# A change to a kernel

A Trainium2 kernel in raw Bass. Each change is traced through the code before it is run; then its result is given, and at the end why.

## The inputs

From the reference program:

~~~python
kernel_name = 'mk_vit_tower_d1_tok_img768_r4_ff21cc'
~~~

The reference program's inputs, by name, type and shape:

~~~text
x: float32 [32, 3, 96, 96]
L0_tok_ln_weight: float32 [3840]
L0_tok_ln_bias: float32 [3840]
L0_tok_proj_weight: float32 [192, 3840]
L0_tok_proj_bias: float32 [192]
L0_attn_time_decay: float32 [192]
L0_attn_time_first: float32 [192]
L0_attn_mix_k: float32 [192]
L0_attn_mix_v: float32 [192]
L0_attn_mix_r: float32 [192]
L0_attn_Wk: float32 [192, 192]
L0_attn_Wv: float32 [192, 192]
L0_attn_Wr: float32 [192, 192]
L0_attn_Wo: float32 [192, 192]
L0_ffn_gate_weight: float32 [16, 192]
L0_ffn_Wg: float32 [16, 768, 192]
L0_ffn_Wu: float32 [16, 768, 192]
L0_ffn_Wd: float32 [16, 192, 768]
L0_ffn_Ws_g: float32 [384, 192]
L0_ffn_Ws_u: float32 [384, 192]
L0_ffn_Ws_d: float32 [192, 384]
~~~

## The kernel

This version passes the check below. Parts that the changes do not touch are left out, as marked.

~~~python
import concourse.bass as bass
from concourse import mybir
from contextlib import ExitStack
B, CH, HW, PATCH = 32, 3, 96, 16
SEG = (HW // PATCH) ** 2
T = B * SEG
C = 192
CB = C - 128
PD = PATCH * PATCH * 5 * CH
WIN = CH * ((PATCH + 2) ** 2 - 4)
KC = 120
NJ = WIN // KC
NT = T // 128
# ... lines 14 to 16 left out
E, TOPK = 16, 2
CAP = -(-T // E * TOPK)
HC = CAP // 2
F = 4 * C
# ... lines 21 to 28 stand in the diff
def vit_tower_kernel(nc, xwin, wshift, kconst, proj_b, chan, wattn, gate_t, wshared, wexp, out):
    fp32 = mybir.dt.float32
    f16 = mybir.dt.float16
    bf16 = mybir.dt.bfloat16
    i32 = mybir.dt.int32
# ... lines 34 to 37 left out
    ds = bass.ds
    ctx = ExitStack()
    with ctx:
        def sb(name, shape, dt=fp32):
# ... lines 42 to 54 stand in the diff
        pbr = sb("pbr", [1, C])
        csum = sb("csum", [128, 2, C])
        st = sb("st", [128, 8, NT])
        nmu, ex2, musq, rstd0, rstd1, rstd2, half = (st[:, k, :] for k in range(7))
# ... lines 59 to 74 stand in the diff
            return R[:, k * SL:k * SL + n]
        xt, dx = flat(R2, 0), flat(R2, 1)
        xm = [flat(R2, 2 + m) for m in range(3)]
        kp, wp, mm, cc, aa, bb, vv, bv, er = (slot(R1, k) for k in range(9))
        num, den, e1, e2, nn = (slot(R2, k) for k in range(5))
        tt = cc
# ... lines 81 to 90 stand in the diff
            o[0] += n
            return a if dt is None else a.bitcast(dt)
        sc = carve(CAP)
# ... lines 94 to 108 left out
        B1 = R1[0:HC, o[0]:o[0] + 2304].bitcast(f16).rearrange("p (g q) -> p g q", g=16)
        o[0] += 2304
# ... lines 111 to 127 stand in the diff
        bits = sb("bits", [128, 31], i32)
        bitf = sb("bitf", [128, 31])
        cnt = sb("cnt", [128, 2], bf16)
        same = sb("same", [128, 128], bf16)
        before = sb("before", [128, 128], bf16)
# ... lines 133 to 139 left out
        idx = sb("idx", [HC, 2 * E], u32)
        ps = ctx.enter_context(nc.psum_tensor("ps", [128, 8, 512], fp32))
        s_kc = sem("s_kc")
        s_xw = [sem(f"s_xw{j}") for j in range(NJ)]
        s_ws = [sem(f"s_ws{j}") for j in range(NJ)]
        s_pb = sem("s_pb")
# ... lines 146 to 153 stand in the diff
        s_wc = sem("s_wc")
        s_xq = sem("s_xq")
# ... lines 156 to 159 left out
        s_rs = [sem(f"s_rs{k}") for k in range(3)]
        s_pl = sem("s_pl")
        s_xn = [sem(f"s_xn{k}") for k in range(2)]
        s_tp = [sem(f"s_tp{k}") for k in range(2)]
        s_xt = [sem(f"s_xt{k}") for k in range(2)]
        s_mix = sem("s_mix")
# ... lines 166 to 172 left out
        s_y = sem("s_y")
        s_at = sem("s_at")
        s_gz = sem("s_gz")
        s_sl = sem("s_sl")
        s_es = sem("s_es")
        s_st = sem("s_st")
        s_est = sem("s_est")
        s_row = sem("s_row")
        s_rowd = sem("s_rowd")
# ... lines 182 to 186 left out
        s_ssg = sem("s_ssg")
        s_sh = sem("s_sh")
        s_dn = sem("s_dn")
# ... lines 190 to 196 stand in the diff
        s_eu = sem("s_eu")
        s_sg = sem("s_sg")
        s_h = sem("s_h")
        s_ed = sem("s_ed")
# ... lines 201 to 206 stand in the diff
        def _(sp):
            sp.dma_start(KCN[:], kconst).then_inc(s_kc, 16)
            for j in range(NJ):
                sp.dma_start(Ws[:, j], wshift[:, j]).then_inc(s_ws[j], 16)
                sp.dma_start(Xs[:, j], xwin[:, j]).then_inc(s_xw[j], 16)
            sp.dma_start(pbr[:], proj_b).then_inc(s_pb, 16)
# ... lines 213 to 232 stand in the diff
            g.memset(half, -0.5)
            g.memset(ones[:], 1.0).then_inc(s_ones, 1)
            g.memset(ident[:], 1.0).then_inc(s_pl, 1)
# ... lines 236 to 238 left out
            g.memset(GZ[:], 0.0).then_inc(s_pl, 1)
            pool.wait_ge(s_pl, 5)
            g.affine_select(out=ident[:], in_=ident[:], compare_op=ALU.is_equal, fill=0.0, base=0,
                            pattern=[[-1, 128]], channel_multiplier=1).then_inc(s_const, 1)
# ... lines 243 to 248 left out
            pool.wait_ge(s_pl, 7)
            g.affine_select(out=samef[:, 1, :], in_=samef[:, 0, :], compare_op=ALU.is_gt, fill=0.0, base=0,
# ... lines 251 to 256 stand in the diff
            pool.wait_ge(s_pl, 9)
            g.affine_select(out=emask[:], in_=emask[:], compare_op=ALU.is_ge, fill=0.0, base=7,
                            pattern=[[8, E]], channel_multiplier=-1).then_inc(s_const, 1)
# ... lines 260 to 262 left out
            g.affine_select(out=rmask[:], in_=rmask[:], compare_op=ALU.is_ge, fill=0.0, base=3,
                            pattern=[[8, E], [4, 2]], channel_multiplier=-1).then_inc(s_const, 1)
            g.iota(iota8[:], pattern=[[1, 8]], base=0, channel_multiplier=0,
                   allow_small_or_imprecise_dtypes=True)
            g.iota(iota18[:], pattern=[[1, 18]], base=1, channel_multiplier=0,
# ... lines 268 to 277 stand in the diff
                g.tensor_scalar(r, v, LN_EPS, None, ALU.add).then_inc(s_pl, 1)
                pool.wait_ge(s_pl, 11 + k)
                g.tensor_tensor(r, r, half, ALU.pow).then_inc(s_rs[k], 1)
# ... lines 281 to 291 stand in the diff
                    pool.wait_ge(s_add[0], e * 16)
                    pool.wait_ge(s_add[1], e * 16)
# ... lines 294 to 306 stand in the diff
        def _(act):
            a = nc.scalar
            for j in range(NJ):
# ... lines 310 to 314 left out
            a.activation(wdec[:], chn[:, :, 3], ACT.Exp).then_inc(s_w, 1)
            act.wait_ge(s_tp[0], 1)
# ... lines 317 to 322 left out
            a.copy(xt[64:128, T + 448:T + HT], ps[0:64, 5, 0:128]).then_inc(s_xt[0], 1)
            act.wait_ge(s_pad, 1)
            for n in range(18):
# ... lines 326 to 332 left out
                else:
                    i = a.activation(er[:, 8 * q:8 * q + 8, 1:SEG + 1], src, ACT.Exp, scale=-1.0)
                i.then_inc(s_ev, 1)
            for part, (s0, s1) in enumerate(((0, SA), (SA, NS))):
# ... lines 337 to 382 stand in the diff
            dve.wait_ge(s_kc, 16)
            v.tensor_copy(Wc[:, :, C], KCN[:, :, 10])
            for j in range(NJ):
                dve.wait_ge(s_ws[j], 16)
                v.tensor_scalar(Wc[:, j, 0:C], Ws[:, j, 0, :], KCN[:, j, 0:1], None, ALU.mult).then_inc(s_acc, 1)
                for s in range(1, 5):
                    dve.wait_ge(s_acc, 4 * j + s)
                    v.scalar_tensor_tensor(Wc[:, j, 0:C], Ws[:, j, s, :], KCN[:, j, s:s + 1], Wc[:, j, 0:C],
                                           ALU.mult, ALU.add).then_inc(s_acc if s < 4 else s_wc, 1)
            for b in range(31):
                v.memset(bits[:, b:b + 1], 1 << (29 - b) if b < 30 else 0)
            last = None
            for b in range(31):
                last = v.memset(bitf[:, b:b + 1], float(1 << (29 - b)) if b < 30 else 0.0)
# ... lines 397 to 416 left out
            def stats(n0, k):
                for i in range(NT):
                    dve.wait_ge(s_b, n0 - NT + i + 1)
                    v.bn_stats(bst[:, i, :], h[:, i, :]).then_inc(s_b, 1)
                for i in range(NT):
                    dve.wait_ge(s_b, n0 + i + 1)
                    last = v.bn_aggr(bag[:, i, :], bst[:, i, :])
                last.then_inc(s_var[k], 1)
            def normalise(k, r):
                dve.wait_ge(s_rs[k], 1)
                dve.wait_ge(s_var[k], 1)
                for i in range(NT):
                    last = v.tensor_scalar(xn[:, i, 0:C], h[:, i, :], bag[:, i, 0:1], r[:, i:i + 1],
                                           ALU.subtract, ALU.mult)
# ... lines 431 to 436 stand in the diff
            v.memset(mm[:, :, 0], NEG)
# ... lines 438 to 441 left out
            for q, (s0, s1) in enumerate(((0, SA), (SA, NS))):
# ... lines 443 to 452 stand in the diff
                                           ALU.mult, ALU.add).then_inc(s_mix, 1)
# ... lines 454 to 460 left out
            for q, (s0, s1) in enumerate(((0, SA), (SA, NS))):
# ... lines 462 to 496 left out
                v.tensor_tensor(yv[:, s0:s1, :], cur(nn), cur(e1), ALU.mult).then_inc(s_y, 1)
            for i in range(NT):
                dve.wait_ge(s_at, min(NT, i // 2 * 2 + 2))
# ... lines 500 to 506 stand in the diff
                ins.then_inc(s_r, 1)
                dve.wait_ge(s_r, r[0])
            dve.wait_ge(s_es, 1)
# ... lines 510 to 514 left out
            def decide(b):
                dve.wait_ge(s_tot, b + 1)
# ... lines 517 to 542 stand in the diff
                        count()
# ... lines 544 to 584 left out
            v.tensor_tensor(A1, A0, ids[:].unsqueeze(2).to_broadcast([HC, 16, 128]), ALU.mult).then_inc(s_cnt, 1)
            dve.wait_ge(s_const, 1)
            v.tensor_reduce(amask[:], ident[:].rearrange("p (q a) -> p a q", a=4), AX.X, ALU.add)
            dve.wait_ge(s_rp, 4)
            rs(v.tensor_tensor(Ld.rearrange("p (e b) -> p e b", e=E), ps[:, 6, 0:E * 18].rearrange("p (e b) -> p e b", e=E),
                               emask[:].unsqueeze(2).to_broadcast([128, E, 18]), ALU.mult))
            rs(v.tensor_reduce(L1, Ld.rearrange("p (e b) -> p b e", e=E), AX.X, ALU.add))
            v.tensor_tensor(Lr.rearrange("p (a b) -> p a b", a=4), L1.unsqueeze(1).to_broadcast([128, 4, 18]),
# ... lines 593 to 618 stand in the diff
            pe.wait_ge(s_kc, 16)
            pe.wait_ge(s_ones, 1)
            for j in range(NJ):
# ... lines 622 to 634 left out
                for i in range(NT):
                    last = t.matmul(ps[:, 6, i:i + 1], Xq[:, j % 2, 128 * i:128 * i + 128], Wc[:, j, C:C + 1],
                                    start=(j == 0 and i == 0), stop=(j == NJ - 1), skip_group_check=True)
                last.then_inc(s_sq, 1)
# ... lines 639 to 659 stand in the diff
                    t.matmul(o_, WA[:, m, 0:128], xm[m][:, 288 * q:288 * q + 288], start=True, stop=False)
                    t.matmul(o_, WA[64 * hf:64 * hf + 64, 4 + m, 0:128],
                             xm[m][64 * hf:64 * hf + 64, T + 288 * (q % 2):T + 288 * (q % 2) + 288],
                             start=False, stop=True).then_inc(s_proj, 1)
                else:
                    for hf in range(2):
                        o_ = ps[64 * hf:64 * hf + 64, n % 8, 0:288]
                        c = HT * hf + 288 * (q - 4)
                        t.matmul(o_, WA[:, m, 128:C], xm[m][:, c:c + 288], start=True, stop=False)
                        last = t.matmul(o_, WA[64 * hf:64 * hf + 64, 4 + m, 128:C],
                                        xm[m][64 * hf:64 * hf + 64, T + 288 * (q - 4):T + 288 * (q - 4) + 288],
                                        start=False, stop=True)
                    last.then_inc(s_proj, 1)
            pe.wait_ge(s_ev, 18)
            pe.wait_ge(s_y, 2)
            for i in range(NT):
# ... lines 676 to 680 left out
                for p0, p1, k0, c0 in pieces:
# ... lines 682 to 703 stand in the diff
            b = 0
            for n in range(3):
                for m in range(FSM):
                    c = FSM * n + m
                    if c >= 2:
# ... lines 709 to 718 stand in the diff
                            last.then_inc(s_gu, 1)
                            total(b + 1)
                    b += 2
                pe.wait_ge(s_sh, FSM * (n + 1))
                for i in range(3):
                    ti = 3 * n + i
# ... lines 725 to 732 stand in the diff
            for b in range(b, 30):
# ... lines 734 to 740 left out
            for d, x in enumerate((af, bf)):
                for hh in range(2):
                    last = t.transpose(ps[0:HC, 6, 256 * d + 128 * hh:256 * d + 128 * hh + 128],
                                       x[:, HC * hh:HC * hh + HC], ident[:])
            last.then_inc(s_rp, 1)
            pe.wait_ge(s_cnt, 34)
            for g_ in range(16):
                last = t.matmul(ps[:, 6, 0:E * 18], A1[:, g_, :], B1[:, g_, :], start=(g_ == 0), stop=(g_ == 15))
            last.then_inc(s_rp, 1)
            pe.wait_ge(s_cnt, 35)
# ... lines 751 to 792 stand in the diff
    from concourse import mybir as _mybir
# ... lines 794 to 826 left out
    def ffn(g, u, d):
        g, u, d = (_np.swapaxes(x, -1, -2) for x in (g, u, d))
        d = d.reshape(d.shape[:-2] + (-1, 128, C))
        d = _np.swapaxes(d, -3, -2).reshape(d.shape[:-3] + (128, -1))
        low = _np.concatenate([g[..., 128:, :], u[..., 128:, :]], axis=-2)
        return _np.concatenate([g[..., :128, :], u[..., :128, :], low, d], axis=-1)
    wshared = ffn(*(src["L0_ffn_Ws_" + k] for k in "gud"))
    wexp = ffn(*(src["L0_ffn_W" + k] for k in "gud"))
    given = {"xwin": xwin, "wshift": wshift, "kconst": kconst, "proj_b": src["L0_tok_proj_bias"][None, :],
             "chan": chan, "wattn": wattn, "gate_t": gate_t, "wshared": wshared, "wexp": wexp}
# ... lines 837 to 846 left out
~~~

## The check

Each version is built for the chip and then run in the instruction-level simulator with its race detector on. The run must end, and the outputs must be finite and agree with the reference within bounds. A version can fail by a data race, a semaphore race, a deadlock, NaN or inf, wrong values, a read of memory that it has not written, or a refusal by the build. The simulator fills memory that was never written with NaN and refuses most reads of bytes that still belong to an earlier tile.

## Change 1, to the kernel above

~~~diff
--- before.py
+++ after.py
@@ -21,8 +21,12 @@
 FM = F // 128
 FS = F * 2 // 4
 FSM = FS // 128
-XR = C + E
-WE = 2 * F + F + FM * C
+XSC = 256.0
+WSC = 2048.0
+XH = 4 * 128 + 2 * E
+FD = FM * C
+WE = 2 * F + F + FD
+WX = 2 * (2 * F + FD) + 2 * F
 RING = 4
 LN_EPS = 1e-5
 NEG = -1e38
@@ -42,13 +46,12 @@
             return ctx.enter_context(nc.sbuf_tensor(name, shape, dt))
         def sem(name):
             return ctx.enter_context(nc.semaphore(name))
-        xrows = nc.dram_tensor("xrows", (T, XR), fp32).ap()
+        xrows = nc.dram_tensor("xrows", (T, XH), f16).ap()
         SL = NS * (SEG + 1)
         R1 = sb("R1", [128, NJ * T + NJ * 5 * C])
         R2 = sb("R2", [128, 5 * SL])
         Xs = R1[0:KC, 0:NJ * T].rearrange("p (j t) -> p j t", j=NJ)
         Ws = R1[0:KC, NJ * T:NJ * T + NJ * 5 * C].rearrange("p (j s c) -> p j s c", j=NJ, s=5)
-        Wc = sb("Wc", [KC, NJ, C + 1])
         Xq = R2[0:KC, 0:2 * T].rearrange("p (b t) -> p b t", b=2)
         KCN = sb("KCN", [KC, NJ, 11])
         ones = sb("ones", [128, 128])
@@ -59,16 +62,22 @@
         bst = sb("bst", [128, NT, 6])
         bag = sb("bag", [128, NT, 2])
         h = sb("h", [128, NT, C])
-        xn = sb("xn", [128, NT, XR])
+        xn = sb("xn", [128, NT, C])
+        XW = sb("XW", [128, NT * XH // 2])
+        Wc = XW[0:KC, 0:NJ * (C + 1)].rearrange("p (j c) -> p j c", j=NJ)
+        xr = XW[:].bitcast(f16).rearrange("p (i c) -> p i c", i=NT)
         ident = sb("ident", [128, 128])
+        ident16 = sb("ident16", [128, 128], f16)
         chn = sb("chn", [128, 2, 5])
         mix1 = sb("mix1", [128, 2, 3])
         wdec = sb("wdec", [128, 2])
         WA = sb("WA", [128, 8, C])
         WG = sb("WG", [128, 2, E])
-        GZ = sb("GZ", [128, 2, 8, 128])
-        WS = sb("WS", [128, 3 * FS + FSM * C])
-        ring = sb("ring", [128, RING, WE])
+        GZ = sb("GZ", [128, 3, 8, 128], f16)
+        WGs = sb("WGs", [128, 2, E])
+        WGh = sb("WGh", [128, 3, E], f16)
+        WS = sb("WS", [128, 2 * (2 * FS + FSM * C) + 2 * FS], f16)
+        ring = sb("ring", [128, RING, WX], f16)
         def slot(R, k):
             return R[:, k * SL:(k + 1) * SL].rearrange("p (s t) -> p s t", s=NS)
         def flat(R, k, n=NS * SEG):
@@ -81,10 +90,11 @@
         yy = flat(R1, 0)
         yA, yB = yy[:, 0:T], yy[:, T:T + HT]
         yv = yy.rearrange("p (s t) -> p s t", s=NS)
-        xt2 = R2[:, 0:2 * T].rearrange("p (k t) -> p k t", k=2)
+        xt2 = R2[:, 0:2 * T].bitcast(f16).rearrange("p (k t) -> p k t", k=4)
         o_fs = 2 * T
         sgs = R2[:, o_fs:o_fs + FSM * 384].rearrange("p (m t) -> p m t", m=FSM)
-        hsT = R2[:, o_fs + FSM * 384:o_fs + 2 * FSM * 384].rearrange("p (m t) -> p m t", m=FSM)
+        hsf = R2[:, o_fs + FSM * 384:o_fs + 2 * FSM * 384].rearrange("p (m t) -> p m t", m=FSM)
+        hsT = R2[:, o_fs + 2 * FSM * 384:o_fs + 3 * FSM * 384].bitcast(f16).rearrange("p (x m t) -> p x m t", x=2, m=FSM)
         o = [0]
         def carve(n, dt=None):
             a = R1[:, o[0]:o[0] + n]
@@ -111,17 +121,21 @@
         Ld = carve(E * 18)
         L1 = carve(18)
         Lr = carve(HC)
-        xg = R1[0:HC, o[0]:o[0] + 2 * 2 * XR].rearrange("p (b h c) -> p b h c", b=2, h=2)
-        o[0] += 4 * XR
-        xgT = R1[:, o[0]:o[0] + 4 * CAP].rearrange("p (b k t) -> p b k t", b=2, k=2)
-        o[0] += 4 * CAP
-        sg = R1[:, o[0]:o[0] + 2 * FM * CAP].rearrange("p (b m t) -> p b m t", b=2, m=FM)
-        o[0] += 2 * FM * CAP
-        hT = R1[:, o[0]:o[0] + 2 * FM * CAP].rearrange("p (b m t) -> p b m t", b=2, m=FM)
-        o[0] += 2 * FM * CAP
+        o_ex = o[0]
         yo = R1[0:HC, o[0]:o[0] + 4 * C].rearrange("p (b h c) -> p b h c", b=2, h=2)
         o[0] += 4 * C
+        xg = R1[0:HC, o[0]:o[0] + 4 * XH].bitcast(f16).rearrange("p (b h c) -> p b h c", b=4, h=2)
+        o[0] += 4 * XH
+        xgT = R1[:, o[0]:o[0] + 4 * CAP].bitcast(f16).rearrange("p (b k t) -> p b k t", b=2, k=4)
+        o[0] += 4 * CAP
+        raw = R1[:, o[0]:o[0] + 2 * WE].rearrange("p (b w) -> p b w", b=2)
+        o[0] += 2 * WE
         assert o[0] <= NJ * T + NJ * 5 * C
+        o_hot = 2 * T + 3 * FSM * 384
+        sg = R2[:, o_hot:o_hot + FM * CAP].rearrange("p (m t) -> p m t", m=FM)
+        hf = R2[:, o_hot + FM * CAP:o_hot + 2 * FM * CAP].rearrange("p (m t) -> p m t", m=FM)
+        hT = R2[:, 0:2 * FM * CAP].bitcast(f16).rearrange("p (b x m t) -> p b x m t", b=2, x=2, m=FM)
+        assert o_hot + 2 * FM * CAP <= 5 * SL
         small = sb("small", [128, 40])
         cand = sb("cand", [128, 1], i32)
         flip = sb("flip", [128, 1], i32)
@@ -146,8 +160,18 @@
         s_ch = sem("s_ch")
         s_wa = sem("s_wa")
         s_wg = sem("s_wg")
-        s_wsh = sem("s_wsh")
-        s_ring = [sem(f"s_ring{k}") for k in range(RING)]
+        s_raw = [sem(f"s_raw{k}") for k in range(2)]
+        s_shi = sem("s_shi")
+        s_slo = sem("s_slo")
+        s_whi = sem("s_whi")
+        s_wlo = sem("s_wlo")
+        s_xhi = sem("s_xhi")
+        s_xlo = sem("s_xlo")
+        s_gwh = sem("s_gwh")
+        s_hs = sem("s_hs")
+        s_hhi = sem("s_hhi")
+        s_hf = sem("s_hf")
+        s_hhi_s = sem("s_hhi_s")
         s_const = sem("s_const")
         s_ones = sem("s_ones")
         s_acc = sem("s_acc")
@@ -190,7 +214,7 @@
         s_ysh = sem("s_ysh")
         s_yd = sem("s_yd")
         s_idx = sem("s_idx")
-        s_xg = [sem(f"s_xg{k}") for k in range(2)]
+        s_xg = [sem(f"s_xg{k}") for k in range(4)]
         s_xgt = sem("s_xgt")
         s_xgs = sem("s_xgs")
         s_eg = sem("s_eg")
@@ -201,6 +225,19 @@
         s_yo = sem("s_yo")
         s_add = [sem(f"s_add{k}") for k in range(2)]
         block = ctx.enter_context(nc.Block())
+        scores = xr[:, :, 512:XH].bitcast(fp32)
+        def split_hi(a, w, to, f, d):
+            n = 2 * f + d
+            a.activation(to[:, 0:n], w[:, 0:n], ACT.Copy, scale=WSC)
+            a.activation(to[0:64, 2 * n:2 * n + f], w[0:64, n:n + f], ACT.Copy, scale=WSC)
+            return a.activation(to[64:128, 2 * n + f:2 * n + 2 * f], w[64:128, n:n + f], ACT.Copy, scale=WSC)
+        def split_lo(v, w, to, f, d):
+            n = 2 * f + d
+            v.scalar_tensor_tensor(to[:, n:2 * n], w[:, 0:n], WSC, to[:, 0:n], ALU.mult, ALU.subtract)
+            v.scalar_tensor_tensor(to[64:128, 2 * n:2 * n + f], w[0:64, n:n + f], WSC, to[0:64, 2 * n:2 * n + f],
+                                   ALU.mult, ALU.subtract)
+            return v.scalar_tensor_tensor(to[0:64, 2 * n + f:2 * n + 2 * f], w[64:128, n:n + f], WSC,
+                                          to[64:128, 2 * n + f:2 * n + 2 * f], ALU.mult, ALU.subtract)
         def tokcol(i):
             return i // 2, 256 * (i % 2)
         @block.sync
@@ -213,20 +250,22 @@
             sp.dma_start(chn[:], chan).then_inc(s_ch, 16)
             sp.dma_start(WA[:], wattn).then_inc(s_wa, 16)
             sp.dma_start(WG[:], gate_t).then_inc(s_wg, 16)
-            sp.dma_start(WS[:], wshared).then_inc(s_wsh, 16)
-            for k in range(RING):
-                sp.dma_start(ring[:, k], wexp[k]).then_inc(s_ring[k], 16)
+            sp.wait_ge(s_y, 2)
+            sp.dma_start(raw[:, 1, 0:3 * FS + FSM * C], wshared).then_inc(s_raw[1], 16)
+            sp.dma_start(raw[:, 0, :], wexp[0]).then_inc(s_raw[0], 16)
+            sp.wait_ge(s_slo, 1)
+            sp.dma_start(raw[:, 1, :], wexp[1]).then_inc(s_raw[1], 16)
             sp.wait_ge(s_row, 1)
-            sp.dma_start(xrows.rearrange("(i p) c -> p i c", p=128), xn[:]).then_inc(s_rowd, 16)
+            sp.dma_start(xrows.rearrange("(i p) c -> p i c", p=128), xr[:]).then_inc(s_rowd, 16)
             for n in range(3):
                 sp.wait_ge(s_ysh, 3 * (n + 1))
                 sp.dma_start(out[384 * n:384 * (n + 1), :].rearrange("(i p) c -> p i c", p=128),
                              h[:, 3 * n:3 * n + 3]).then_inc(s_yd, 16)
-            wgroup = wexp.rearrange("(g k) p w -> g k p w", k=RING)
-            with sp.Fori(1, E // RING) as grp:
-                for k in range(RING):
-                    sp.wait_ge(s_ed, grp * RING + (k + 1 - RING))
-                    sp.dma_start(ring[:, k], wgroup[ds(grp, 1), k].rearrange("a p w -> p (a w)")).then_inc(s_ring[k], 16)
+            wpair = wexp.rearrange("(g b) p w -> g b p w", b=2)
+            with sp.Fori(1, E // 2) as pair:
+                for b in range(2):
+                    sp.wait_ge(s_wlo, pair * 2 + (b - 1))
+                    sp.dma_start(raw[:, b], wpair[ds(pair, 1), b].rearrange("a p w -> p (a w)")).then_inc(s_raw[b], 16)
         @block.gpsimd
         def _(pool):
             g = nc.gpsimd
@@ -251,6 +290,8 @@
                             pattern=[[1, 128]], channel_multiplier=-1).then_inc(s_pl, 1)
             pool.wait_ge(s_pl, 8)
             g.tensor_copy(same[:], samef[:, 0, :])
+            pool.wait_ge(s_const, 1)
+            g.tensor_copy(ident16[:], ident[:])
             g.tensor_copy(before[:], samef[:, 1, :]).then_inc(s_const, 1)
             g.affine_select(out=emask[:], in_=emask[:], compare_op=ALU.is_ge, fill=0.0, base=0,
                             pattern=[[-8, E]], channel_multiplier=1).then_inc(s_pl, 1)
@@ -268,10 +309,10 @@
                    allow_small_or_imprecise_dtypes=True)
             g.iota(ids[:].rearrange("p (h s) -> p h s", h=2), pattern=[[HC, 2], [CAP, 8]], base=0,
                    channel_multiplier=1, allow_small_or_imprecise_dtypes=True).then_inc(s_const, 1)
-            pool.wait_ge(s_wg, 16)
-            for k, kn in ((0, 128), (1, CB)):
+            pool.wait_ge(s_gwh, 2)
+            for k in range(3):
                 for s in range(8):
-                    last = g.tensor_copy(GZ[0:kn, k, s, :].rearrange("p (e q) -> p e q", e=E)[:, :, s], WG[0:kn, k, :])
+                    last = g.tensor_copy(GZ[:, k, s, :].rearrange("p (e q) -> p e q", e=E)[:, :, s], WGh[:, k, :])
             last.then_inc(s_gz, 1)
             for k, (v, r) in enumerate(((ex2, rstd0), (bag[:, :, 1], rstd1), (bag[:, :, 1], rstd2))):
                 pool.wait_ge(s_var[k], 1)
@@ -281,11 +322,11 @@
             pool.wait_ge(s_idx, 1)
             pool.wait_ge(s_rowd, 16)
             def gather(e):
-                if e >= 2:
-                    pool.wait_ge(s_yo, e - 1)
+                if e >= 4:
+                    pool.wait_ge(s_yo, e - 3)
                 for hh in range(2):
-                    g.indirect_dma_start(xg[:, e % 2, hh, :], None, xrows,
-                                         bass.IndirectOffsetOnAxis(idx[:, 2 * e + hh:2 * e + hh + 1], 0)).then_inc(s_xg[e % 2], 16)
+                    g.indirect_dma_start(xg[:, e % 4, hh, :], None, xrows,
+                                         bass.IndirectOffsetOnAxis(idx[:, 2 * e + hh:2 * e + hh + 1], 0)).then_inc(s_xg[e % 4], 16)
             def scatter(e):
                 pool.wait_ge(s_yo, e + 1)
                 if e:
@@ -294,13 +335,19 @@
                 for hh in range(2):
                     g.indirect_dma_start(out, bass.IndirectOffsetOnAxis(idx[:, 2 * e + hh:2 * e + hh + 1], 0),
                                          yo[:, e % 2, hh, :], None, compute_op=ALU.add).then_inc(s_add[hh], 16)
-            gather(0)
-            gather(1)
+            for e in range(3):
+                gather(e)
             pool.wait_ge(s_yd, 48)
             for e in range(E):
-                if e + 2 < E:
-                    gather(e + 2)
-                scatter(e)
+                for q in range(2):
+                    pool.wait_ge(s_hhi, 2 * e + q + 1)
+                    g.tensor_tensor(hT[:, e % 2, 1, 3 * q:3 * q + 3, :], hf[:, 3 * q:3 * q + 3, :],
+                                    hT[:, e % 2, 0, 3 * q:3 * q + 3, :], ALU.subtract).then_inc(s_h, 1)
+                if e:
+                    scatter(e - 1)
+                if e + 3 < E:
+                    gather(e + 3)
+            scatter(E - 1)
             pool.wait_ge(s_add[0], 16 * E)
             pool.wait_ge(s_add[1], 16 * E)
         @block.scalar
@@ -337,46 +384,67 @@
                 for k, x in enumerate((aa, bb, e1, e2)):
                     act.wait_ge(s_arg, 4 * part + k + 1)
                     a.activation(x[:, s0:s1, 1:], x[:, s0:s1, 1:], ACT.Exp).then_inc(s_exp, 1)
-            act.wait_ge(s_tp[1], 1)
-            a.copy(xt2[:, 0, 0:512], ps[:, 0, :])
-            a.copy(xt2[:, 0, 512:1024], ps[:, 1, :])
-            a.copy(xt2[:, 0, 1024:T], ps[:, 2, 0:128])
-            for p in (0, 64):
-                a.copy(xt2[p:p + 64, 1, 0:512], ps[0:64, 3, :])
-                a.copy(xt2[p:p + 64, 1, 512:1024], ps[0:64, 4, :])
-                last = a.copy(xt2[p:p + 64, 1, 1024:T], ps[0:64, 5, 0:128])
+            for i in range(NT):
+                act.wait_ge(s_xn[1], i + 1)
+                a.copy(xr[:, i, 0:C], xn[:, i, :])
+                a.copy(xr[:, i, C:256], xn[:, i, 128:C]).then_inc(s_xhi, 1)
+            act.wait_ge(s_raw[1], 16)
+            split_hi(a, raw[:, 1, :], WS, FS, FSM * C).then_inc(s_shi, 1)
+            act.wait_ge(s_raw[0], 16)
+            split_hi(a, raw[:, 0, :], ring[:, 0, :], F, FD).then_inc(s_whi, 1)
+            for k in range(4):
+                act.wait_ge(s_tp[1], k + 1)
+                last = a.copy(xt2[:, k, 0:1024], ps[:, k, :].bitcast(f16))
+            for k in range(4):
+                last = a.copy(xt2[:, k, 1024:T], ps[:, 4, 64 * k:64 * k + 64].bitcast(f16))
             last.then_inc(s_xt[1], 1)
             act.wait_ge(s_sl, 1)
-            a.activation(sc, ps[:, 6, 0:CAP], ACT.Exp, scale=-1.0).then_inc(s_es, 1)
+            a.activation(sc, ps[:, 6, 0:CAP], ACT.Exp, scale=-1.0 / (XSC * WSC)).then_inc(s_es, 1)
             act.wait_ge(s_st, 1)
-            a.activation(xn[:, :, C:XR], ps[:, 7, 0:NT * E].rearrange("p (i e) -> p i e", i=NT), ACT.Exp,
-                         scale=-1.0).then_inc(s_est, 1)
+            a.activation(scores, ps[:, 7, 0:NT * E].rearrange("p (i e) -> p i e", i=NT), ACT.Exp,
+                         scale=-1.0 / (XSC * WSC)).then_inc(s_est, 1)
             for n in range(3):
                 for m in range(FSM):
                     c = FSM * n + m
                     act.wait_ge(s_gu, c + 1)
-                    if m == 0 and n:
-                        act.wait_ge(s_sh, FSM * n)
-                    a.activation(sgs[:, m, :], ps[:, 2 * (c % 2), 0:384], ACT.Silu).then_inc(s_ssg, 1)
+                    if n:
+                        act.wait_ge(s_hs, c + 1 - FSM)
+                    a.activation(sgs[:, m, :], ps[:, 2 * (c % 2), 0:384], ACT.Silu, scale=1.0 / (XSC * WSC)).then_inc(s_ssg, 1)
+                    act.wait_ge(s_hs, c + 1)
+                    if n and m == 0:
+                        act.wait_ge(s_dn, 3 * n)
+                    a.copy(hsT[:, 0, m, :], hsf[:, m, :]).then_inc(s_hhi_s, 1)
             def xg_out(b):
-                a.copy(xgT[:, b, 0, :], ps[:, 4, 0:CAP])
-                a.copy(xgT[0:64, b, 1, :], ps[0:64, 4, CAP:2 * CAP])
-                a.copy(xgT[64:128, b, 1, :], ps[0:64, 4, CAP:2 * CAP]).then_inc(s_xgs, 1)
-            def gates(e, b, last=False):
+                a.copy(xgT[:, b, :, :], ps[:, 4, 0:2 * CAP].bitcast(f16).rearrange("p (k t) -> p k t", k=4)).then_inc(s_xgs, 1)
+            act.wait_ge(s_raw[1], 32)
+            split_hi(a, raw[:, 1, :], ring[:, 1, :], F, FD).then_inc(s_whi, 1)
+            act.wait_ge(s_xgt, 1)
+            xg_out(0)
+            def gates(g4, k):
+                e = g4 * 4 + k
+                b = k % 2
                 for q in range(2):
                     act.wait_ge(s_eg, 2 * e + q + 1)
-                    a.activation(sg[:, b, 3 * q:3 * q + 3, :].rearrange("p m t -> p (m t)"), ps[:, q, 0:3 * CAP],
-                                 ACT.Silu).then_inc(s_sg, 1)
-                if not last:
+                    a.activation(sg[:, 3 * q:3 * q + 3, :], ps[:, q, 0:3 * CAP].rearrange("p (m t) -> p m t", m=3),
+                                 ACT.Silu, scale=1.0 / (XSC * WSC)).then_inc(s_sg, 1)
+                for q in range(2):
+                    act.wait_ge(s_hf, 2 * e + q + 1)
+                    if q == 0 and not (isinstance(g4, int) and e < 2):
+                        act.wait_ge(s_ed, e - 1)
+                    a.copy(hT[:, b, 0, 3 * q:3 * q + 3, :], hf[:, 3 * q:3 * q + 3, :]).then_inc(s_hhi, 1)
+                if not (isinstance(g4, int) and e == E - 1):
                     act.wait_ge(s_xgt, e + 2)
                     xg_out(1 - b)
-            act.wait_ge(s_xgt, 1)
-            xg_out(0)
-            with act.Fori(0, E // 2 - 1) as pair:
-                for b in range(2):
-                    gates(pair * 2 + b, b)
-            gates(E - 2, 0)
-            gates(E - 1, 1, True)
+                if not (isinstance(g4, int) and e + 2 >= E):
+                    act.wait_ge(s_raw[b], 8 * (e - k) + 16 * (k // 2) + (32 if b == 0 else 48))
+                    split_hi(a, raw[:, b, :], ring[:, (k + 2) % RING, :], F, FD).then_inc(s_whi, 1)
+            for k in range(4):
+                gates(0, k)
+            with act.Fori(1, E // 4 - 1) as g4:
+                for k in range(4):
+                    gates(g4, k)
+            for k in range(4):
+                gates(E // 4 - 1, k)
         @block.vector
         def _(dve):
             v = nc.vector
@@ -431,6 +499,14 @@
                     last.then_inc(s_xn[k - 1], 1)
             stats(3 + 2 * NT, 1)
             normalise(1, rstd1)
+            dve.wait_ge(s_wg, 16)
+            v.tensor_scalar(WGs[:], WG[:], WSC, None, ALU.mult).then_inc(s_gwh, 1)
+            dve.wait_ge(s_gwh, 1)
+            v.tensor_copy(WGh[:, 0, :], WGs[:, 0, :])
+            v.tensor_copy(WGh[0:64, 2, :], WGs[0:64, 1, :]).then_inc(s_mix, 1)
+            dve.wait_ge(s_mix, 1)
+            v.tensor_tensor(WGh[:, 1, :], WGs[:, 0, :], WGh[:, 0, :], ALU.subtract)
+            v.tensor_tensor(WGh[64:128, 2, :], WGs[0:64, 1, :], WGh[0:64, 2, :], ALU.subtract).then_inc(s_gwh, 1)
             v.tensor_scalar(mix1[:], chn[:, :, 0:3], -1.0, None, ALU.add).then_inc(s_mix, 1)
             v.memset(kp[:, :, 0], NEG)
             v.memset(vv[:, :, 0], 0.0)
@@ -443,10 +519,10 @@
                 v.tensor_scalar(wp[:, s0:s1, 1:], wp[:, s0:s1, 1:], wdec[:, q:q + 1], None, ALU.subtract).then_inc(s_v, 1)
             dve.wait_ge(s_xt[0], 1)
             v.tensor_tensor(dx[:, 1:], xt[:, 1:], xt[:, 0:NS * SEG - 1], ALU.subtract).then_inc(s_mix, 1)
-            dve.wait_ge(s_mix, 2)
+            dve.wait_ge(s_mix, 3)
             v.tensor_copy(dx.rearrange("p (s t) -> p s t", t=SEG)[:, :, 0],
                           xt.rearrange("p (s t) -> p s t", t=SEG)[:, :, 0]).then_inc(s_mix, 1)
-            dve.wait_ge(s_mix, 3)
+            dve.wait_ge(s_mix, 4)
             for m in range(3):
                 for q, (c0, c1) in enumerate(((0, T), (T, T + HT))):
                     v.scalar_tensor_tensor(xm[m][:, c0:c1], dx[:, c0:c1], mix1[:, q, m:m + 1], xt[:, c0:c1],
@@ -500,7 +576,18 @@
                 v.tensor_tensor(h[:, i, :], h[:, i, :], ps[:, i // 2, 256 * (i % 2):256 * (i % 2) + C],
                                 ALU.add).then_inc(s_b, 1)
             stats(3 + 4 * NT, 2)
+            dve.wait_ge(s_rs[2], 1)
+            v.tensor_scalar(rstd2, rstd2, XSC, None, ALU.mult).then_inc(s_rs[2], 1)
+            dve.wait_ge(s_rs[2], 2)
             normalise(2, rstd2)
+            for i in range(NT):
+                dve.wait_ge(s_xhi, i + 1)
+                v.tensor_tensor(xr[:, i, 256:256 + C], xn[:, i, :], xr[:, i, 0:C], ALU.subtract)
+                v.tensor_tensor(xr[:, i, 256 + C:512], xn[:, i, 128:C], xr[:, i, C:256], ALU.subtract).then_inc(s_xlo, 1)
+            dve.wait_ge(s_shi, 1)
+            split_lo(v, raw[:, 1, :], WS, FS, FSM * C).then_inc(s_slo, 1)
+            dve.wait_ge(s_whi, 1)
+            split_lo(v, raw[:, 0, :], ring[:, 0, :], F, FD).then_inc(s_wlo, 1)
             r = [0]
             def rs(ins):
                 r[0] += 1
@@ -517,26 +604,35 @@
                 rs(v.tensor_scalar(flip[:], ps[:, 7, 256:257], CAP - 0.5, bitf[:, b:b + 1], ALU.is_lt, ALU.mult))
                 rs(v.scalar_tensor_tensor(cand[:], cand[:], bits[:, b + 1:b + 2], flip[:], ALU.bitwise_xor, ALU.bitwise_xor))
             def shared_up(c):
+                n, m = c // FSM, c % FSM
                 dve.wait_ge(s_ssg, c + 1)
-                if c % FSM == 0 and c:
-                    dve.wait_ge(s_dn, 3 * (c // FSM))
-                v.tensor_tensor(hsT[:, c % FSM, :], sgs[:, c % FSM, :], ps[:, 2 * (c % 2) + 1, 0:384],
-                                ALU.mult).then_inc(s_sh, 1)
+                if n:
+                    dve.wait_ge(s_sh, c + 1 - FSM)
+                v.scalar_tensor_tensor(hsf[:, m, :], ps[:, 2 * (c % 2) + 1, 0:384], 1.0 / WSC, sgs[:, m, :],
+                                       ALU.mult, ALU.mult).then_inc(s_hs, 1)
+            def shared_lo(c):
+                m = c % FSM
+                dve.wait_ge(s_hhi_s, c + 1)
+                v.tensor_tensor(hsT[:, 1, m, :], hsf[:, m, :], hsT[:, 0, m, :], ALU.subtract).then_inc(s_sh, 1)
             def shared_out(i):
                 dve.wait_ge(s_dn, i + 1)
-                v.tensor_tensor(h[:, i, :], h[:, i, :], ps[:, 4 + i % 2, 0:C], ALU.add).then_inc(s_ysh, 1)
+                v.scalar_tensor_tensor(h[:, i, :], ps[:, 4 + i % 2, 0:C], 1.0 / (XSC * WSC), h[:, i, :],
+                                       ALU.mult, ALU.add).then_inc(s_ysh, 1)
             count()
             b = 0
             for n in range(3):
                 for m in range(FSM):
                     decide(b), count()
+                    if m:
+                        shared_lo(FSM * n + m - 1)
                     decide(b + 1), count()
                     b += 2
                     shared_up(FSM * n + m)
                     if n == 0 and m == 0:
                         dve.wait_ge(s_est, 1)
-                        rs(v.tensor_scalar(xn[:, :, C:XR], xn[:, :, C:XR], 1.0, None, ALU.add))
-                        v.reciprocal(xn[:, :, C:XR], xn[:, :, C:XR]).then_inc(s_row, 1)
+                        rs(v.tensor_scalar(scores, scores, 1.0, None, ALU.add))
+                        v.reciprocal(scores, scores).then_inc(s_row, 1)
+                shared_lo(FSM * n + 2)
                 for i in range(3):
                     decide(b)
                     if b < 29:
@@ -593,26 +689,41 @@
                             amask[:].unsqueeze(2).to_broadcast([128, 4, 18]), ALU.mult).then_inc(s_cnt, 1)
             dve.wait_ge(s_rp, 5)
             v.tensor_copy(idx[:], ps[0:HC, 7, 320:320 + 2 * E]).then_inc(s_idx, 1)
-            def expert(e, b, first=False):
+            dve.wait_ge(s_whi, 2)
+            split_lo(v, raw[:, 1, :], ring[:, 1, :], F, FD).then_inc(s_wlo, 1)
+            def outputs(g4, k):
+                e = g4 * 4 + k
+                dve.wait_ge(s_ed, e + 1)
+                if not (isinstance(g4, int) and e < 2):
+                    dve.wait_ge(s_add[0], (e - 1) * 16)
+                    dve.wait_ge(s_add[1], (e - 1) * 16)
+                for hh in range(2):
+                    last = v.tensor_scalar(yo[:, k % 2, hh, :], ps[0:HC, 5 + k % 2, 256 * hh:256 * hh + C],
+                                           xg[:, k, hh, 512:XH].bitcast(fp32)[:, ds(e, 1)], 1.0 / (XSC * WSC),
+                                           ALU.mult, ALU.mult)
+                last.then_inc(s_yo, 1)
+            def hidden(g4, k):
+                e = g4 * 4 + k
                 for q in range(2):
                     dve.wait_ge(s_sg, 2 * e + q + 1)
                     dve.wait_ge(s_eu, 2 * e + q + 1)
-                    v.tensor_tensor(hT[:, b, 3 * q:3 * q + 3, :].rearrange("p m t -> p (m t)"),
-                                    sg[:, b, 3 * q:3 * q + 3, :].rearrange("p m t -> p (m t)"),
-                                    ps[:, 2 + q, 0:3 * CAP], ALU.mult).then_inc(s_h, 1)
-                dve.wait_ge(s_ed, e + 1)
-                if not first:
-                    dve.wait_ge(s_add[0], (e - 1) * 16)
-                    dve.wait_ge(s_add[1], (e - 1) * 16)
-                for hh in range(2):
-                    last = v.tensor_scalar(yo[:, b, hh, :], ps[0:HC, 5, 256 * hh:256 * hh + C],
-                                           xg[:, b, hh, ds(e + C, 1)], None, ALU.mult)
-                last.then_inc(s_yo, 1)
-            expert(0, 0, True)
-            expert(1, 1, True)
-            with dve.Fori(1, E // 2) as pair:
-                for b in range(2):
-                    expert(pair * 2 + b, b)
+                    if not (isinstance(g4, int) and e == 0):
+                        dve.wait_ge(s_h, 2 * e + q - 1)
+                    v.scalar_tensor_tensor(hf[:, 3 * q:3 * q + 3, :], ps[:, 2 + q, 0:3 * CAP].rearrange("p (m t) -> p m t", m=3),
+                                           1.0 / WSC, sg[:, 3 * q:3 * q + 3, :], ALU.mult, ALU.mult).then_inc(s_hf, 1)
+                if not (isinstance(g4, int) and e + 2 >= E):
+                    dve.wait_ge(s_whi, e + 3)
+                    split_lo(v, raw[:, k % 2, :], ring[:, (k + 2) % RING, :], F, FD).then_inc(s_wlo, 1)
+            def group(g4):
+                for k in range(4):
+                    hidden(g4, k)
+                    if not (isinstance(g4, int) and g4 == 0 and k == 0):
+                        outputs(g4 if k else g4 - 1, (k + 3) % 4)
+            group(0)
+            with dve.Fori(1, E // 4 - 1) as g4:
+                group(g4)
+            group(E // 4 - 1)
+            outputs(E // 4 - 1, 3)
         @block.tensor
         def _(pe):
             t = nc.tensor
@@ -639,21 +750,20 @@
             pe.wait_ge(s_pb, 16)
             t.matmul(ps[:, 5, 256:256 + C], ones[0:1, :], pbr[0:1, :], start=False, stop=True,
                      skip_group_check=True).then_inc(s_tok, 1)
-            def transposes(k):
-                for i in range(NT):
-                    pe.wait_ge(s_xn[k], i + 1)
-                    t.transpose(ps[:, i // 4, 128 * (i % 4):128 * (i % 4) + 128], xn[:, i, 0:128], ident[:])
-                    last = t.transpose(ps[0:64, 3 + i // 4, 128 * (i % 4):128 * (i % 4) + 128], xn[:, i, 128:C], ident[:])
-                last.then_inc(s_tp[k], 1)
-            pe.wait_ge(s_const, 1)
-            transposes(0)
+            for i in range(NT):
+                if i == 0:
+                    pe.wait_ge(s_const, 1)
+                pe.wait_ge(s_xn[0], i + 1)
+                t.transpose(ps[:, i // 4, 128 * (i % 4):128 * (i % 4) + 128], xn[:, i, 0:128], ident[:])
+                last = t.transpose(ps[0:64, 3 + i // 4, 128 * (i % 4):128 * (i % 4) + 128], xn[:, i, 128:C], ident[:])
+            last.then_inc(s_tp[0], 1)
             pe.wait_ge(s_wa, 16)
             pe.wait_ge(s_xt[0], 1)
             for n in range(18):
                 m, q = n // 6, n % 6
                 if n >= 8:
                     pe.wait_ge(s_ev, n - 7)
-                pe.wait_ge(s_mix, 3 + 2 * (m + 1))
+                pe.wait_ge(s_mix, 4 + 2 * (m + 1))
                 if q < 4:
                     hf = q // 2
                     o_ = ps[:, n % 8, 0:288]
@@ -682,22 +792,35 @@
                     last = t.matmul(ps[p0:p1, b, c:c + C], yB[k0:k0 + 64, c0:c0 + p1 - p0], WA[k0:k0 + 64, 7, :],
                                     start=False, stop=True, skip_group_check=True)
                 last.then_inc(s_at, 1)
-            transposes(1)
+            pe.wait_ge(s_const, 2)
+            for k in range(4):
+                for i in range(NT):
+                    pe.wait_ge(s_xhi if k < 2 else s_xlo, i + 1)
+                    to = ps[:, k, 64 * i:64 * i + 64] if i < 8 else ps[:, 4, 64 * k:64 * k + 64]
+                    last = t.transpose(to.bitcast(f16), xr[:, i, 128 * k:128 * k + 128], ident16[:])
+                last.then_inc(s_tp[1], 1)
             pe.wait_ge(s_xt[1], 1)
             pe.wait_ge(s_gz, 1)
+            terms = ((0, 0), (1, 0), (0, 2), (2, 1), (2, 3))
             for s in range(8):
-                t.matmul(ps[:, 6, 0:CAP], GZ[:, 0, s, :], xt2[:, 0, CAP * s:CAP * s + CAP], start=(s == 0), stop=False)
-                last = t.matmul(ps[:, 6, 0:CAP], GZ[0:64, 1, s, :], xt2[0:64, 1, CAP * s:CAP * s + CAP],
-                                start=False, stop=(s == 7))
+                for x, (w, k) in enumerate(terms):
+                    last = t.matmul(ps[:, 6, 0:CAP], GZ[:, w, s, :], xt2[:, k, CAP * s:CAP * s + CAP],
+                                    start=(s == 0 and x == 0), stop=(s == 7 and x == 4))
             last.then_inc(s_sl, 1)
             for i in range(NT):
-                t.matmul(ps[:, 7, E * i:E * i + E], xt2[:, 0, 128 * i:128 * i + 128], WG[:, 0, :], start=True, stop=False)
-                last = t.matmul(ps[:, 7, E * i:E * i + E], xt2[0:64, 1, 128 * i:128 * i + 128], WG[0:64, 1, :],
-                                start=False, stop=True)
+                for x, (w, k) in enumerate(terms):
+                    last = t.matmul(ps[:, 7, E * i:E * i + E], xt2[:, k, 128 * i:128 * i + 128], WGh[:, w, :],
+                                    start=(x == 0), stop=(x == 4))
             last.then_inc(s_st, 1)
             pe.wait_ge(s_est, 1)
-            pe.wait_ge(s_wsh, 16)
-            pe.wait_ge(s_const, 2)
+            pe.wait_ge(s_slo, 1)
+            def split_product(o_, W, f, d, w, m, x):
+                n = 2 * f + d
+                hi = f * w + 128 * m
+                last_ch = 2 * n + f * w + 128 * m
+                for y, (c, k) in enumerate(((hi, 0), (n + hi, 0), (hi, 2), (last_ch, 1), (last_ch, 3))):
+                    last = t.matmul(o_, W[:, c:c + 128], x[k], start=(y == 0), stop=(y == 4))
+                return last
             def total(b):
                 pe.wait_ge(s_cnt, b + 1)
                 t.matmul(ps[:, 7, 256:257], same[:], cnt[:, 0:1], start=True, stop=True).then_inc(s_tot, 1)
@@ -709,10 +832,7 @@
                         pe.wait_ge(s_sh, c - 1)
                     for w in range(2):
                         o_ = ps[:, 2 * (c % 2) + w, 0:384]
-                        t.matmul(o_, WS[:, FS * w + 128 * m:FS * w + 128 * m + 128], xt2[:, 0, 384 * n:384 * n + 384],
-                                 start=True, stop=False)
-                        last = t.matmul(o_, WS[64 * w:64 * w + 64, 2 * FS + 128 * m:2 * FS + 128 * m + 128],
-                                        xt2[64 * w:64 * w + 64, 1, 384 * n:384 * n + 384], start=False, stop=True)
+                        last = split_product(o_, WS, FS, FSM * C, w, m, [xt2[:, k, 384 * n:384 * n + 384] for k in range(4)])
                         if w == 0:
                             total(b)
                         else:
@@ -725,8 +845,10 @@
                     if ti >= 2:
                         pe.wait_ge(s_ysh, ti - 1)
                     for m in range(FSM):
-                        last = t.matmul(ps[:, 4 + ti % 2, 0:C], hsT[:, m, 128 * i:128 * i + 128],
-                                        WS[:, 3 * FS + C * m:3 * FS + C * m + C], start=(m == 0), stop=(m == FSM - 1))
+                        for y, (x, w) in enumerate(((0, 0), (0, 1), (1, 0))):
+                            c = (2 * FS + FSM * C) * w + 2 * FS + C * m
+                            last = t.matmul(ps[:, 4 + ti % 2, 0:C], hsT[:, x, m, 128 * i:128 * i + 128], WS[:, c:c + C],
+                                            start=(m == 0 and y == 0), stop=(m == FSM - 1 and y == 2))
                     last.then_inc(s_dn, 1)
                     total(b)
                     b += 1
@@ -751,42 +873,53 @@
             pe.wait_ge(s_const, 4)
             t.matmul(ps[0:HC, 7, 320:320 + 2 * E], Lr, rmask[:].rearrange("p e h -> p (e h)"), start=True,
                      stop=True).then_inc(s_rp, 1)
-            def xg_in(b):
+            def xg_in(k):
                 for hh in range(2):
-                    t.transpose(ps[:, 4, HC * hh:HC * hh + HC], xg[:, b, hh, 0:128], ident[0:HC, 0:HC])
-                    last = t.transpose(ps[0:64, 4, CAP + HC * hh:CAP + HC * hh + HC], xg[:, b, hh, 128:C], ident[0:HC, 0:HC])
+                    for x in range(4):
+                        o_ = ps[:, 4, HC * x + HC // 2 * hh:HC * x + HC // 2 * hh + HC // 2]
+                        last = t.transpose(o_.bitcast(f16), xg[:, k, hh, 128 * x:128 * x + 128], ident16[0:HC, 0:HC])
                 last.then_inc(s_xgt, 1)
-            pe.wait_ge(s_xg[0], 32)
-            xg_in(0)
-            def expert(grp, k, last_one=False):
-                e = grp * RING + k
+            def up(g4, k):
+                e = g4 * 4 + k
                 b = k % 2
-                W = ring[:, k, :]
-                pe.wait_ge(s_ring[k], grp * 16 + 16)
+                pe.wait_ge(s_wlo, e + 1)
                 pe.wait_ge(s_xgs, e + 1)
                 for q in range(2):
+                    if not (isinstance(g4, int) and e == 0):
+                        pe.wait_ge(s_hf, 2 * e + q - 1)
                     for w in range(2):
                         for m in range(3 * q, 3 * q + 3):
                             o_ = ps[:, 2 * w + q, CAP * (m - 3 * q):CAP * (m - 3 * q) + CAP]
-                            t.matmul(o_, W[:, F * w + 128 * m:F * w + 128 * m + 128], xgT[:, b, 0, :],
-                                     start=True, stop=False)
-                            last = t.matmul(o_, W[64 * w:64 * w + 64, 2 * F + 128 * m:2 * F + 128 * m + 128],
-                                            xgT[64 * w:64 * w + 64, b, 1, :], start=False, stop=True)
+                            last = split_product(o_, ring[:, k, :], F, FD, w, m, [xgT[:, b, x, :] for x in range(4)])
                         last.then_inc(s_eg if w == 0 else s_eu, 1)
-                if not last_one:
-                    pe.wait_ge(s_xg[1 - b], grp * (16 * RING) + 32 * ((k + 1) // 2 + 1))
-                    xg_in(1 - b)
+                if not (isinstance(g4, int) and e == E - 1):
+                    pe.wait_ge(s_xg[(k + 1) % 4], g4 * 32 + 32 * ((k + 1) // 4 + 1))
+                    xg_in((k + 1) % 4)
+            def down(g4, k):
+                e = g4 * 4 + k
                 pe.wait_ge(s_h, 2 * e + 2)
+                if not (isinstance(g4, int) and e < 2):
+                    pe.wait_ge(s_yo, e - 1)
                 for hh in range(2):
                     for m in range(FM):
-                        last = t.matmul(ps[0:HC, 5, 256 * hh:256 * hh + C], hT[:, b, m, HC * hh:HC * hh + HC],
-                                        W[:, 3 * F + C * m:3 * F + C * m + C], start=(m == 0), stop=(m == FM - 1))
+                        for y, (x, w) in enumerate(((0, 0), (0, 1), (1, 0))):
+                            c = (2 * F + FD) * w + 2 * F + C * m
+                            last = t.matmul(ps[0:HC, 5 + k % 2, 256 * hh:256 * hh + C],
+                                            hT[:, k % 2, x, m, HC * hh:HC * hh + HC], ring[:, k, c:c + C],
+                                            start=(m == 0 and y == 0), stop=(m == FM - 1 and y == 2))
                 last.then_inc(s_ed, 1)
-            with pe.Fori(0, E // RING - 1) as grp:
-                for k in range(RING):
-                    expert(grp, k)
-            for k in range(RING):
-                expert(E // RING - 1, k, k == RING - 1)
+            def group(g4):
+                for k in range(4):
+                    up(g4, k)
+                    if not (isinstance(g4, int) and g4 == 0 and k == 0):
+                        down(g4 if k else g4 - 1, (k + 3) % 4)
+            pe.wait_ge(s_xg[0], 32)
+            xg_in(0)
+            group(0)
+            with pe.Fori(1, E // 4 - 1) as g4:
+                group(g4)
+            group(E // 4 - 1)
+            down(E // 4 - 1, 3)
 def kernel(**inputs):
     import numpy as _np
     import concourse.bacc as _bacc
~~~

### Trace

1. The hunks, in order.
 - Constants: XR goes; XSC, WSC, XH = 544, FD = 6·192 = 1152, WX = 2·(1536+1152)+1536 = 6912 appear; WE stays 3456.
 - Buffers: xrows becomes f16; Wc moves into XW, shared with xr; ident16, GZ, WGs, WGh, WS and ring change; xt2, hsf, hsT, xg, xgT, raw, sg, hf and hT are carved from R1 and R2.
 - Semaphores: s_raw, s_shi/slo, s_whi/wlo, s_xhi/xlo, s_gwh, s_hs, s_hhi, s_hf, s_hhi_s, four s_xg.
 - sync: weights staged through raw. gpsimd: ident16, GZ from WGh, gathers, hT low half, scatters. scalar: high halves, PSUM copies, gates. vector: low halves, s_mix counts, shared and expert steps. tensor: f16 transposes, five-term products, double down bank 5 + k%2.

2. SBUF sizes. T = 1152, NT = 9, C = 192, CAP = 144, HC = 72, FS = 384, FSM = 3, F = 768, FM = 6, WIN = 960, NJ = 8. The ring was 4·3456·4 = 55296 bytes and is now 4·6912·2 = 55296. WS was (1152+576)·4 = 6912 and is now (2·(768+576)+768)·2 = 6912. GZ was 8192 and is 3·8·128·2 = 6144. xn shrinks by 576. Wc was 8·193·4 = 6176; XW is 9·544/2·4 = 9792. ident16 256, WGs 128, WGh 96. Growth is about 1.5 KiB. The total cannot be formed because lines are left out.

3. R1 carve. R1 has 8·1152+8·5·192 = 16896 words. New tail: yo 768, xg 4·544 = 2176, xgT 576, raw 6912; sum 10432. The assert needs o_ex at most 6464. B1 takes 2304; Ld, L1, Lr take 288+18+72 = 378; sc 144. The old tail was 4·208+576+1728+1728+768 = 5632. The remaining carves are in left-out lines, so the exact value is not visible; A0 and A1 may be [72,16,128] f16 or bf16, 1024 words each, giving about 4900 plus the remaining carves. The assert is plausible.

4. R2. SL = 32·37 = 1184, so 5·SL = 5920. o_hot = 2304+3·1152 = 5760; adding 2·6·144 = 1728 gives 7488. The assert `o_hot + 2 * FM * CAP <= 5 * SL` needs a check of NS. T is 32 batches of 36, with C = 192 split as 128 plus 64, and `HT` is half of T = 576; flat has T+HT columns, so NS = 48 sequences. Then SL = 48·37 = 1776 and 5·SL = 8880. The correction stands: 7488 ≤ 8880. R2 slots in flat form agree with `xt[64:128, T + 448:T + HT]`.

5. Does raw overlap live R1? yy is flat(R1,0), words 0..1728, and R1 slots run to 9·1776 = 15984, so raw lies under bb, vv, bv and er. SP waits `sp.wait_ge(s_y, 2)` first. The y products are the last DVE step of the recurrence, and both read R2 (nn, e1). Scalar's exponentials of aa, bb precede them through s_exp, and the er use is in the lines before s_y. The PE reads xm in R2 and yy in R1. yy at 0..1728 is below raw. That closes for the printed lines.

6. Does anything carved early overwrite yy? sc is written by scalar after s_sl, which follows s_at on the PE in order. xr and xn are not in R1. xt2 in R2 words 0..2304 is written after s_tp[1], which follows normalise(2), after s_at. num and den are at slot 0..1; all R2 readers finished before s_y 2. Closed.

7. XW: Wc is read by the PE in the projection. xr is first written by scalar `a.copy(xr[:, i, 0:C], ...)` after s_xn[1], and that follows s_at, so PE's reads are done. Wc sits on partitions 0..119; the write comes much later. Closed.

8. xr layout. Row: 0:192 hi, 192:256 hi of channels 128..192 again, 256:448 lo, 448:512 lo again, 512:544 scores as 16 fp32. Transposes of columns 128k: k=0 hi 0..127; k=1 hi 128..191 twice; k=2 lo; k=3 lo twice. terms: (0,0) WGh0·hi, (1,0) WGlo·hi, (0,2) WGhi·lo, (2,1) and (2,3) with WGh[:,2] = hi on 0..63 and lo on 64..127. Correct. Values xn·256 stay about 1500 in f16, and the lo part is fine.

9. WG. `v.tensor_scalar(WGs[:], WG[:], ...)` reads WG[:, 1, :] on 128 partitions. The shape is [128,2,E] and `gate_t` fills WG[:]; sp.dma_start(WG[:], gate_t) covers it. WGh[64:128,2] takes two SBUF inputs WGs[0:64] and WGh[0:64], same quadrant. Output quadrant shifts by 64 for 64 partitions. s_gwh 1 then 2. The single s_gwh wait between is on DVE's own increments; gpsimd waits 2. WGh[:,0] and [0:64,2] are ordered by s_mix 1. PE reads WGh after s_gz, which follows s_gwh 2. Closed.

10. s_mix counts. Before: mix1 1, dx 2, copy 3, then xm. Now WGh 1, mix1 2, dx 3, copy 4. dve waits 3 before the copy, 4 before xm, and PE waits `4 + 2 * (m + 1)`. mix1's increment is covered by s_mix 4. Closed. Does anything earlier use s_mix in left-out lines? None can be told.

11. s_rs[2]: gpsimd increments once, DVE waits 1, scales, increments to 2, waits 2. normalise waits s_rs ≥ 1. `s_rs[2]` is incremented by Pool and DVE, but DVE waits 1 before its own. Closed. DVE reads rstd2 after Pool's pow.

12. s_xn[1] in normalise: `last.then_inc(s_xn[k - 1], 1)` stands inside the loop and `i + 1` is waited. The line is in the passing code; per-i waits existed in transposes(1). The final tensor_scalar for i writes xn before the increment. Closed.

13. f16 transpose into PSUM. `to` for i<8 is 64 words of bank k, 128 f16. Bank k holds 8·64 = 512 words. i = 8 uses bank 4, words 64k. Output f16 equals input f16. The Trainium skill's PSUM page says a 2-byte transpose writes pairs in aligned words, correct for unit step and even counts. Banks 0..4 held attention output; DVE's read of it finished before xn[1] of i: normalise(2) comes after all h additions. Scalar reads bank k with `s_tp[1] >= k+1` while the PE writes bank 4 for k' later; banks differ from 4 until all are done: the copies of k=0..3 read only banks 0..3. PE during k=1 writes bank 1 and bank 4; scalar reads bank 0. Bank 4 is read after s_tp 4. Closed.

14. f16 reads of PSUM by scalar are legal, any dtype. Is `ident16` ready? Pool writes ident16 then before, with s_const on `before`, a later Pool instruction. PE waits `s_const >= 2`. The increment is on the later instruction, each a Pool copy on its own cores; a core starts the next after its share of the prior, and completion of all eight cores for the later implies theirs of the earlier. Closed. Pool waits s_const 1 before reading ident: affine_select's increment. Closed.

15. Staging semaphores. raw[1]: shared 16, wexp1 32, then 3, 5, ... raw[0]: wexp0 16, wexp2 32. In the SP loop, pair p, b: wait s_wlo ≥ 2p+b−1. Expert 2p+b loads into raw[b] after expert 2p+b−2 is split: s_wlo needs 2p+b−1. Correct, and lo is after hi. For raw[1] at p=1, s_wlo 2. Experts 2..15. Closed.

16. Scalar's `8 * (e - k) + 16 * (k // 2) + (32 if b == 0 else 48)`: e=0 b=0: 32, expert 2. e=1: 48, expert 3, which is the third on raw[1]. e=2: 48, expert 4. e=4: 32+32 = 64: expert 6 is the fourth on raw[0], 64. Correct.

17. Ring slot reuse: split_hi of e+2 into slot (k+2)%4 overwrites expert e−2. Scalar has waited `s_ed >= e - 1` in gates(e), which completes down(e−2). split_lo by DVE waits s_whi e+3. whi counts: 0→1, 1→2, expert j→j+1. Correct.

18. split_hi/lo layout: n = 2f+d; source has 0..2f main, 2f..3f low rows... The ffn packing is `[g128, u128, low, d]` where low is g[128:] stacked over u[128:] on partitions 0..63 and 64..127, of width f. So raw columns are 0:f g, f:2f u, 2f:3f low, 3f:3f+d down. The expected order in the kernel is main, then d, then low: `w[:, n:n + f]` with n = 2f+d. The printed `_np.concatenate([... low, d], axis=-1)` lies outside every hunk and gives low before d. With f = 768, the down product reads columns 1536.. which hold low. All bytes are written and finite, so this would give wrong values if the run got there.

19. Pool order against DVE order. Pool now runs `pool.wait_ge(s_gwh, 2)`, then the GZ copies, then the loop that does `pool.wait_ge(s_var[k], 1)` and `...then_inc(s_rs[k], 1)`. Earlier this place waited only on s_wg, a DMA. Who raises s_gwh? Only DVE, by `v.tensor_scalar(WGs[:], ...)` and the WGh subtract, and both stand after `normalise(1, rstd1)`. normalise(1) begins with `dve.wait_ge(s_rs[1], 1)`. s_rs[1] is raised by the k = 1 trip of Pool's loop, which lies behind the s_gwh wait in the same queue. Pool needs s_gwh = 2 and sees 0; DVE needs s_rs[1] = 1 and sees 0. Even the first use, s_rs[0] for the token normalisation, comes from the same Pool loop, so DVE is held there earlier. No other printed line raises s_rs or s_gwh before then.

20. Remaining places, briefly. Expert loop: Pool's gather(e+3) waits s_yo e; outputs(e−1) gives it after hidden(e), and xg_in(e+1) needs only gather(e+1), issued two trips before. Banks 5 and 6 alternate with `s_yo >= e - 1`. hf is guarded by `s_h >= 2e + q - 1`. No further cycle appears.

21. Weighing: the weight order of step 18 is a certain value fault but lies far downstream. The cycle of step 19 is met first, on every schedule, before the attention part starts: Pool waits on s_gwh, DVE waits on s_rs, and SP, scalar and tensor then starve behind them. The forecast is a hang.

Verdict before the run: it deadlocks (chance of passing: 2 in 100).

### Result

The version deadlocked.

~~~text
DeadlockException: Deadlock detected!
simulate(): machine quiescent with 59 timeline(s) still parked — deadlock:
  core 0 I-1070: parked on SemWait { wait: SyncWait { sync_type: semaphore, id: 145, ant_name: Some("s_rs0"), wait_mode: sem_ge_imm, wait_value: Some(1), wait_reg: None }, receive_overhead_ns: 11 }
  core 0 I-140: parked on SemWait { wait: SyncWait { sync_type: semaphore, id: 129, ant_name: Some("s_gwh"), wait_mode: sem_ge_imm, wait_value: Some(2), wait_reg: None }, receive_overhead_ns: 35 }
  core 0 I-2220: parked on SemWait { wait: SyncWait { sync_type: semaphore, id: 149, ant_name: Some("s_xn0"), wait_mode: sem_ge_imm, wait_value: Some(1), wait_reg: None }, receive_overhead_ns: 29 }
[cut]
~~~

## Why change 1 failed

Another version passed the same check. Against the failing version (the hunks that bear on the fault; 5 others are left out):

~~~diff
--- before.py
+++ after.py
@@ -309,12 +310,13 @@
                    allow_small_or_imprecise_dtypes=True)
             g.iota(ids[:].rearrange("p (h s) -> p h s", h=2), pattern=[[HC, 2], [CAP, 8]], base=0,
                    channel_multiplier=1, allow_small_or_imprecise_dtypes=True).then_inc(s_const, 1)
-            pool.wait_ge(s_gwh, 2)
-            for k in range(3):
-                for s in range(8):
-                    last = g.tensor_copy(GZ[:, k, s, :].rearrange("p (e q) -> p e q", e=E)[:, :, s], WGh[:, k, :])
-            last.then_inc(s_gz, 1)
             for k, (v, r) in enumerate(((ex2, rstd0), (bag[:, :, 1], rstd1), (bag[:, :, 1], rstd2))):
+                if k == 2:
+                    pool.wait_ge(s_gwh, 2)
+                    for w in range(3):
+                        for s in range(8):
+                            last = g.tensor_copy(GZ[:, w, s, :].rearrange("p (e q) -> p e q", e=E)[:, :, s], WGh[:, w, :])
+                    last.then_inc(s_gz, 1)
                 pool.wait_ge(s_var[k], 1)
                 g.tensor_scalar(r, v, LN_EPS, None, ALU.add).then_inc(s_pl, 1)
                 pool.wait_ge(s_pl, 11 + k)
@@ -962,7 +964,7 @@
         d = d.reshape(d.shape[:-2] + (-1, 128, C))
         d = _np.swapaxes(d, -3, -2).reshape(d.shape[:-3] + (128, -1))
         low = _np.concatenate([g[..., 128:, :], u[..., 128:, :]], axis=-2)
-        return _np.concatenate([g[..., :128, :], u[..., :128, :], low, d], axis=-1)
+        return _np.concatenate([g[..., :128, :], u[..., :128, :], d, low], axis=-1)
     wshared = ffn(*(src["L0_ffn_Ws_" + k] for k in "gud"))
     wexp = ffn(*(src["L0_ffn_W" + k] for k in "gud"))
     given = {"xwin": xwin, "wshift": wshift, "kconst": kconst, "proj_b": src["L0_tok_proj_bias"][None, :],
~~~

Pool runs one in-order queue. Change 1 put `pool.wait_ge(s_gwh, 2)` before the GZ copies, which stand ahead of the loop whose `g.tensor_tensor(r, r, half, ALU.pow).then_inc(s_rs[k], 1)` raises s_rs. Only Vector raises s_gwh, in two steps placed after `normalise(1, rstd1)`. Vector stops even earlier, waiting for s_rs[0], which Pool's first trip would raise. Each waits for the other. The message prints both sides: I-140 wants s_gwh at 2 and I-1070 wants s_rs0 at 1. I-2220, waiting for s_xn0, is starved behind them.

In the passing kernel Pool waited there with `pool.wait_ge(s_wg, 16)`, which a DMA satisfies without Vector.

The repair moves the wait and copies under `if k == 2:`. By then Pool has raised s_rs[0] and s_rs[1], so Vector can pass normalise(1) and bring s_gwh to 2. This cures the cycle. The deciding rule is in the code: program order plus waits. A chip would hang too (not run): the Trainium skill's hang page names an unsatisfiable set of semaphore waits as a usual cause.

The trace's second fault, `low, d` packed where the splits expect the down weights first, is absent from the passing version, which returns `d, low`.

The trace in hindsight. Step 19 decided it, and its remark that Vector is held earlier, at s_rs[0], matches I-1070.

Recounted, no step's conclusion is false. In step 4 the opening "5·SL = 5920" is wrong: NS = 48 gives 5·1776 = 8880, as the same step then corrects.

Step 3's size of o_ex is a guess, and step 5's "raw lies under bb, vv, bv and er" rests on it: raw starts at o_ex + 3520, so an o_ex of about 4900 would reach aa too. NS in step 4 is inferred. The step 3 and 4 asserts held, since the program ran. Step 18's wrong values are not run here; the repair changes that packing.

To carry over. When a wait on a DMA is replaced by a wait on another engine's result, list what that engine still needs from the waiting queue before it gives that result, and check that none of it stands behind the new wait.
